# A change to a kernel

A Trainium2 kernel in raw Bass. Each change is traced through the code before it is run; then its result is given, and at the end why.

## The inputs

From the reference program:

~~~python
kernel_name = 'mk_flamingo_gated_d4_seqx_r8_8a6472'
~~~

The reference program's inputs, by name, type and shape:

~~~text
x: float32 [4, 512, 128]
ctx_1024: float32 [4, 77, 128]
mask_BxSxS2_bk0: bool [4, 512, 77]
mask_Bx1x1xS2_bf1: bool [4, 1, 1, 77]
g_xattn: float32 [4]
g_ffn: float32 [4]
L0_xattn_Wq: float32 [128, 128]
L0_xattn_bq: float32 [128]
L0_xattn_Wk: float32 [128, 128]
L0_xattn_bk: float32 [128]
L0_xattn_Wv: float32 [128, 128]
L0_xattn_bv: float32 [128]
L0_xattn_Wo: float32 [128, 128]
L0_xattn_bo: float32 [128]
L0_ffn_router_w: float32 [128, 8]
L0_ffn_router_b: float32 [8]
L0_ffn_expert_w: float32 [8, 128, 128]
L0_ffn_expert_b: float32 [8, 128]
L1_xattn_Wq: float32 [128, 128]
L1_xattn_Wk: float32 [128, 128]
L1_xattn_Wv: float32 [128, 128]
L1_xattn_gq: float32 [128]
L1_xattn_bq: float32 [128]
L1_xattn_gk: float32 [128]
L1_xattn_bk: float32 [128]
L1_xattn_gv: float32 [128]
L1_xattn_bv: float32 [128]
L1_ffn_gate_w: float32 [8, 128]
L1_ffn_wg: float32 [8, 512, 128]
L1_ffn_bg: float32 [8, 512]
L1_ffn_wi: float32 [8, 512, 128]
L1_ffn_bi: float32 [8, 512]
L1_ffn_wo: float32 [8, 128, 512]
L1_ffn_bo: float32 [8, 128]
L2_xattn_Wq: float32 [128, 1024]
L2_xattn_bq: float32 [1024]
L2_xattn_Wk: float32 [128, 1024]
L2_xattn_bk: float32 [1024]
L2_xattn_Wv: float32 [128, 1024]
L2_xattn_bv: float32 [1024]
L2_xattn_Wo: float32 [1024, 128]
L2_xattn_bo: float32 [128]
L2_ffn_g1: float32 [128]
L2_ffn_Wq: float32 [128, 128]
L2_ffn_Wdkv: float32 [128, 64]
L2_ffn_Wuk: float32 [64, 128]
L2_ffn_Wuv: float32 [64, 128]
L2_ffn_Wo: float32 [128, 128]
L2_ffn_g2: float32 [128]
L2_ffn_gate_w: float32 [128, 8]
L2_ffn_w1: float32 [8, 128, 256]
L2_ffn_w2: float32 [8, 256, 128]
L3_xattn_w_q: float32 [128, 128]
L3_xattn_b_q: float32 [128]
L3_xattn_w_k: float32 [128, 128]
L3_xattn_b_k: float32 [128]
L3_xattn_w_v: float32 [128, 128]
L3_xattn_b_v: float32 [128]
L3_xattn_w_o: float32 [128, 128]
L3_xattn_b_o: float32 [128]
L3_ffn_Wp1: float32 [128, 128]
L3_ffn_bp1: float32 [128]
L3_ffn_Wp2: float32 [128, 8]
L3_ffn_bp2: float32 [8]
L3_ffn_W1: float32 [8, 128, 256]
L3_ffn_b1: float32 [8, 256]
L3_ffn_W2: float32 [8, 256, 128]
L3_ffn_b2: float32 [8, 128]
L3_ffn_Wo: float32 [128, 128]
L3_ffn_bo: float32 [128]
~~~

## The kernel

This version passes the check below. Parts that the changes do not touch are left out, as marked.

~~~python
import numpy as np
import concourse.bass as bass
from concourse import mybir
from contextlib import ExitStack
F32 = mybir.dt.float32
BF16 = mybir.dt.bfloat16
F16 = mybir.dt.float16
I32 = mybir.dt.int32
U8 = mybir.dt.uint8
ALU = mybir.AluOpType
ACT = mybir.ActivationFunctionType
AX = mybir.AxisListType
B, S, D = 4, 512, 128
KEYS = 77
H, HD = 16, 8
HD2 = 64
P = 128
TB = S // P
NT = B * TB
HK = H * KEYS
RG = 4
GK = H // RG * KEYS
CK = B * KEYS
NC = -(-HK // P)
LAST = HK - (NC - 1) * P
E = 8
# ... lines 27 to 30 left out
VE = HD + 1
HALF = 4
PIECES = 3
BANK = 512
# ... lines 35 to 49 left out
X0, F0, X1, F1, X2, MLA, MOE, X3, F3 = range(9)
KV1 = 2
ROUNDS = {X0: 1, F0: 1, X1: 2, F1: 1, X2: 1, MLA: 2, MOE: 1, X3: 1, F3: 1}
# ... lines 53 to 55 left out
ROUND0 = {s: before(ROUNDS, s, KV1) + (KV1 if s == X1 else 0) for s in range(9)}
TURN0 = {s: before(TURNED, s, 1) + (1 if s == X1 else 0) + (B - 1 if s == X0 else 0) for s in range(9)}
X_NEW = {X0: NT, F0: NT, X1: NT, F1: 2 * B, X2: NT, MLA: B, MOE: NT * E, X3: NT, F3: B}
XNEW0 = {s: 2 + sum(X_NEW[i] for i in range(s)) for s in range(10)}
# ... lines 60 to 66 stand in the diff
WARM = {MLA: 8, F3: 6}
FOLDS = 3 * H
BY_DVE = FOLDS // 3
EARLY = 3
# ... lines 71 to 76 stand in the diff
LEAD = 8
LAG = 5
RINGS = 3
HOLD = 4
# ... lines 81 to 83 left out
VROW = H * 2 * VE
VCOLS = TB * VROW + 2 * (16 - VE)
def extra(k):
    for name, every, offset, first, count in (("keys", 16, -20, 1, B), ("queries", 16, -18, 1, B), ("values", 16, -6, 0, B),
                                              ("turn", 4, -3, 0, QUADS), ("out", 8, 15, 0, UNITS),
                                              ("mix", 16, 24, 0, B), ("write", 16, 27, 0, B),
                                              ("rows", 16, 35, 0, 2), ("rows", 16, 32, 2, 3), ("rows", 16, 35, 3, B),
                                              ("route", 16, 38, 0, 2), ("route", 16, 44, 2, 3), ("route", 16, 38, 3, B)):
# ... lines 92 to 105 left out
class Tile:
    def __init__(self, g, u, k):
        self.k = k
        self.n = k if g is None else g * u + k
        self.group = k // TB if g is None else (g + k // TB if u == TB else None)
    def slot(self, m):
        return self.k % m
def skewed_loop(eng, steps, total, unroll):
# ... lines 114 to 128 left out
class Chain:
    def __init__(self, eng, sem, base=0):
        self.eng, self.sem, self.base, self.k = eng, sem, base, 0
    def link(self, ins):
        self.k += 1
# ... lines 134 to 140 stand in the diff
          ("1gw", E), ("1bo", D), ("below", P), ("lane", P), ("step", NT), ("tile", SLOTS),
          ("order", K2 * NT), ("row", 1), ("spare", SLOTS), ("again", E * NT), ("one", 1)],
# ... lines 143 to 157 left out
def build(nc, x_in, packed, w_ffn1, w_moe, w_mla, split2, w_ffn3, rope, mask1, mask3, normed1, sums1, out):
    ctx = ExitStack()
    with ctx:
        def sb(name, shape, dt=F32):
            return ctx.enter_context(nc.sbuf_tensor(name, shape, dt))
        def sem(name):
            return ctx.enter_context(nc.semaphore(name))
        W = sb("W", [P, PACKED])
        def w(name, rows=P):
            a, n = PLACE[name]
            return W[0:rows, a:a + n]
        x = sb("x", [P, NT, D])
        FT = sb("FT", [P, B * S])
# ... lines 171 to 174 left out
        KBD = sb("KBD", [P, B, HK])
        KBG = KBD[:, :, :].rearrange("p b n -> p (b n)")[:, 0:B * GK].rearrange("p (b n) -> p b n", b=B)
        VW = sb("VW", [P, B, NC, D])
        VBD = sb("VBD", [P, HK])
        att = sb("att", [P, 4, HK])
        PT = sb("PT", [P, 2, NC, P])
# ... lines 181 to 184 left out
        identb = sb("identb", [P, P], BF16)
        cmaskb = sb("cmaskb", [P, HK], BF16)
        tg = sb("tg", [P, 8])
# ... lines 188 to 191 left out
        rstd = sb("rstd", [P, NT])
        rrms = sb("rrms", [P, NT])
# ... lines 194 to 201 stand in the diff
        chosen = sb("chosen", [P, B], I32)
        r_s = PT[:, 0, 0:TB, :]
# ... lines 204 to 211 left out
        VBD_at = (VBD[:, :], att[:, 3, :])
        VBD0_at = VBD_at + (C[:, HK:2 * HK], C[:, 2 * HK:3 * HK])
        KBD_flat = KBD[:, :, :].rearrange("p b n -> p (b n)")
# ... lines 215 to 227 left out
        W1E = U[:, :].rearrange("p (e n) -> p e n", e=E)
# ... lines 229 to 235 stand in the diff
        PT_flat = PT[:, :, :, :].rearrange("p a c n -> p (a c n)")
        mask3_f = PT_flat[:, 0:CK]
# ... lines 238 to 258 left out
        src_row, dst_row, owner = (VBD[:, 704 + k * SLOTS:704 + (k + 1) * SLOTS].bitcast(I32) for k in range(3))
        W1M = U[:, 0:E * HID2].rearrange("p (e n) -> p e n", e=E)
# ... lines 261 to 267 stand in the diff
        oT_s = C[:, 2 * B * S:2 * B * S + S]
# ... lines 269 to 295 left out
        ps = ctx.enter_context(nc.psum_tensor("ps", [P, 8, BANK], F32))
# ... lines 297 to 302 left out
        s_stats, s_aggr, s_ve, s_rstd, s_xn = map(sem, ("stats_done", "aggregated", "var_eps", "rstd_done", "normed"))
        turned, turned_sb = sem("turned"), sem("turned_copied")
        x_new = sem("x_new")
# ... lines 306 to 309 left out
        q_ps, q_sb = sem("q_ps"), sem("q_sb")
        side_ps, side_sb, offset_set = sem("side_ps"), sem("side_sb"), sem("offset_set")
        rot_ps, rope_chain, roped = sem("rot_ps"), sem("rope_chain"), sem("roped")
        y_set, tables_set, scratch = sem("y_set"), sem("tables_set"), sem("scratch")
        kv_ps, kv_sb, kv_chain = sem("kv_ps"), sem("kv_sb"), sem("kv_chain")
        kbd, vbd, vw_ps, vw_sb, vw_bo = map(sem, ("kbd_done", "vbd_done", "vw_ps", "vw_sb", "vw_bo"))
        fold_ps, fold_act, fold_dve = sem("fold_ps"), sem("fold_act"), sem("fold_dve")
        ctx_sb = sem("ctx_projected")
# ... lines 318 to 323 stand in the diff
        diag_set, pv_ps, oT_sb, m_rec = map(sem, ("diag_set", "pv_ps", "oT_sb", "m_rec"))
        first_ps, k_flat, q_flat, k_chain, q_chain, k_split, q_split = map(
# ... lines 326 to 332 stand in the diff
        pol, pol_sb, sel_done, sel_chain = sem("pol"), sem("pol_sb"), sem("sel_done"), sem("sel_chain")
        h3_ps, h3_sb, r3_ps, r3_sb, o3_ps = map(sem, ("h3_ps", "h3_sb", "r3_ps", "r3_sb", "o3_ps"))
# ... lines 335 to 344 left out
        rows_in = [sem(f"rows_in{b}") for b in range(B)]
# ... lines 346 to 348 left out
        def tiles_before(s):
            return LAYER[s] * NT
        def wait(eng, sm, value):
            if isinstance(value, int) and value <= 0:
                return
            eng.wait_ge(sm, value)
# ... lines 355 to 362 left out
        def batch(t, b):
            v = t[:, bass.ds(b, 1)]
            return v.rearrange("p b n -> p (b n)") if len(v.shape) == 3 else v.rearrange("p b c n -> p (b c n)")
        def heads(a):
            return a.rearrange("p (h k) -> p h k", k=KEYS)
        def by_group(a):
            return a.rearrange("p (g h k) -> p g h k", g=RG, k=KEYS)
        def group_scores(s):
            if s == X2:
                return heads(flat[:, 0:HK])
            return ps[:, 0:RG, 0:GK].rearrange("p g (h k) -> p g h k", k=KEYS)
        def over_group_keys(a):
            return a.rearrange("p (g h) -> p g h", g=RG).unsqueeze(3).to_broadcast([P, RG, H // RG, KEYS])
        SPLIT = H - 6
        def over_keys(a):
            return a.unsqueeze(2).to_broadcast([P, H, KEYS])
# ... lines 379 to 387 left out
        def folded(u):
            h, k = fold_of(u)
# ... lines 390 to 395 stand in the diff
            return READS[name, n]
        def probabilities(n, g):
            return homes[4 * (n % 2) + g]
        def starts(eng, s):
            if s > X0:
                eng.wait_ge(x_new, XNEW0[s])
        block = ctx.enter_context(nc.Block())
        @block.sync
        def _(sp):
# ... lines 405 to 446 left out
            def stack(side, n):
                b, c = divmod(n, 4)
                sp.wait_ge((k_spilled, q_spilled)[side], 16 * (b + 1))
                for i in range(PIECES):
                    for j in range(PIECES):
# ... lines 452 to 458 stand in the diff
                if n < HOLD:
                    sp.wait_ge(rows_zero, 2 * (n + 1))
                else:
                    sp.wait_ge(kq_ps, WAYS * TB * (n - HOLD + 1))
# ... lines 463 to 467 left out
            sp.wait_ge(x_new, XNEW0[MOE])
# ... lines 469 to 476 left out
        def _(pe):
            mm = pe.matmul
            ident = w("ident")
# ... lines 480 to 515 left out
            def turn_weights(n):
                pe.wait_ge(w_ready, n + 1)
                pe.transpose(ps[:, 2, 0:P], w_all[:, :, :].rearrange("p t e -> p (t e)"), ident).then_inc(wT_ps, 1)
            def weighted_bias(n):
                pe.wait_ge(tables_set, 3)
                pe.wait_ge(wT_sb, n + 1)
                for b in range(B):
                    rows = slice(TB * E * b, TB * E * (b + 1))
                    mm(ps[:, 2 + b, :], wT_s[rows, :], bias_rows[n][rows, :], start=True, stop=True).then_inc(wb_ps, 1)
# ... lines 525 to 535 stand in the diff
            def keys_values(s, part=None):
                if s in (X0, X3):
# ... lines 538 to 540 left out
                    if part in (0, None):
                        mm(ps[:, k0, 0:CK], w(f"{l}wk"), w("ctxT"), start=True, stop=True).then_inc(kv_ps, 1)
                    if part in (1, None):
                        mm(ps[:, k0 + 1, 0:CK], w(f"{l}wv"), w("ctxT"), start=True, stop=True).then_inc(kv_ps, 1)
# ... lines 545 to 555 left out
                else:
                    pe.wait_ge(out_sb, SLOTS)
                    pe.wait_ge(wo_set, SLOTS)
                    for u in range(FOLDS):
# ... lines 560 to 564 left out
                        lhs = (w("2wqT")[rows, c * D:(c + 1) * D],
# ... lines 566 to 579 left out
            def cross(s):
                n0 = tiles_before(s)
                def score(t):
# ... lines 583 to 588 left out
                    if s == X2:
                        for c in range(3):
# ... lines 591 to 593 left out
                            if causal:
                                m = mm(flat[:, a:z], identb[:, :], cmaskb[:, a:z], start=False, stop=True)
                    else:
# ... lines 597 to 607 stand in the diff
                    if isinstance(t.n, int) and t.n == 0 and s in FOLD:
                        pe.wait_ge(vw_sb, (FOLD[s] + 1) * B + 1)
                    if s == X1 and t.n == 0:
                        pe.wait_ge(turned_sb, TURN0[X1] + 2 * B + 1)
                    for k in range(3):
                        pe.wait_ge(probsT, t.n * 3 + 3 * n0 + k + 1)
                        if s == X0 and k == 1 and 1 <= t.n <= 2 * PARTS:
                            pe.wait_ge(side_sb, side_piece(t.n - 1) + 1)
                        for c in range(4 * k, min(4 * k + 4, NC)):
                            m = P if c < NC - 1 else LAST
                            q = pe.transpose(ps[0:m, (3 if s == X2 else 4) + k, (c % 4) * P:(c % 4 + 1) * P],
                                             att[:, 2 + t.slot(2), c * P:c * P + m], ident)
                        q.then_inc(probsT_ps, 1)
# ... lines 621 to 639 stand in the diff
                        for c in range(4 * k, min(4 * k + 4, NC)):
# ... lines 641 to 643 left out
                    q.then_inc(attn_out, 1)
                if s != X2:
# ... lines 646 to 660 stand in the diff
                x0 = XNEW0[MOE]
# ... lines 662 to 927 left out
            def score(step, way):
# ... lines 929 to 935 stand in the diff
            def score_by_key(step, j):
                n, g = divmod(step, WAYS)
# ... lines 938 to 940 left out
                wait(pe, kq_exp, t - RINGS + 1)
                rows = SIGNS + PIECES * WAYS
                mm(ps[:, 2 * (t % RINGS) + 1, 0:S - j * P], keys[0:rows, n % HOLD, g, j * P:(j + 1) * P],
                   queries[0:rows, n % HOLD, g, j * P:S], start=True, stop=True).then_inc(kq_ps, 1)
            def weigh(n, j):
# ... lines 946 to 990 left out
            def q3(b):
                turned_copied(X3, b)
                pe.wait_ge(q_sb, b + B)
                mm(ps[:, 6, :], w("3wq"), xT_at[b % 2], start=True, stop=True).then_inc(q_ps, 1)
            def rotate(b):
                pe.wait_ge(q_sb, b + B + 1)
                wait(pe, roped, b - 1)
                mm(ps[:, 7 if b == B - 1 else 4 + b % 2, :], w("rot"), FT[:, b * S:(b + 1) * S], start=True, stop=True)\
                    .then_inc(rot_ps, 1)
            pe.wait_ge(extra_read, read("route", B - 1))
# ... lines 1001 to 1020 stand in the diff
            pe.wait_ge(pol_sb, 1)
# ... lines 1022 to 1047 left out
        def _(act):
            go = act.activation
            ident = w("ident")
# ... lines 1051 to 1062 left out
            def copy_vw(b, k0):
                vw = VW[:, b, :, :].rearrange("p c n -> p (c n)")
                go(vw[:, 0:4 * D], ps[:, k0, :], ACT.Copy)
                go(vw[:, 4 * D:8 * D], ps[:, k0 + 1, :], ACT.Copy)
                go(vw[:, 8 * D:9 * D], ps[:, k0 + 2, 0:D], ACT.Copy)
# ... lines 1068 to 1074 stand in the diff
                    b_ = w(f"{LAYER[s]}b")
                    k_to, v_to = (kT_s, vT_s) if s == X0 else (k3_s, v3_s)
                    k0 = 0 if s == X0 else 2
                    act.wait_ge(*((ld["a"], 16) if s == X0 else (ld["e"], 32)))
                    if part in (0, None):
                        act.wait_ge(kv_ps, KV_PS0[s] + 1)
                        go(k_to, ps[:, k0, 0:CK], ACT.Identity, bias=b_[:, 1:2]).then_inc(kv_sb, 1)
# ... lines 1082 to 1098 left out
            def cross(s, scale):
                n0 = tiles_before(s)
                k0 = 3 if s == X2 else 4
                def stage(t):
                    act.wait_ge(scores, t.n + n0 + 1)
                    q = FT[:, bass.ds(t.n * P, P)]
                    if s == X1:
                        go(qs[:, t.slot(2), :], q, ACT.Copy, scale=HD ** -0.5).then_inc(staged, 1)
                    else:
                        go(qs[:, t.slot(2), :], q, ACT.Copy).then_inc(staged, 1)
                def exponent(t):
# ... lines 1110 to 1122 left out
                    act.wait_ge(probsT_ps, t.n * 3 + 3 * n0 + 3)
                    go(att[:, 2 + t.slot(2), :], att[:, t.slot(2), :], ACT.Exp, scale=scale).then_inc(expd, 1)
                def evacuate(t):
                    act.wait_ge(attn_out, t.n + n0 + 1)
                    for k in range(3):
                        act.wait_ge(probsT_ps, t.n * 3 + 3 * n0 + k + 7)
                        if k < 2:
                            go(PT[:, t.slot(2), 4 * k:4 * k + 4, :].rearrange("p c n -> p (c n)"), ps[:, k0 + k, :],
                               ACT.Copy).then_inc(probsT, 1)
# ... lines 1132 to 1140 stand in the diff
                        act.wait_ge(turned_sb, TURN0[X1] + 2 * B + 1)
                if s == X0:
                    return stage, evacuate, exponent
                if s == X1:
                    def stage_next(t):
                        if not isinstance(t.n, int) or t.n >= 2:
# ... lines 1147 to 1161 stand in the diff
            def copy_wT(n):
                act.wait_ge(wT_ps, n + 1)
                go(wT_s, ps[:, 2, 0:P], ACT.Copy).then_inc(wT_sb, 1)
# ... lines 1165 to 1194 left out
                def weigh(j):
                    act.wait_ge(out_ps, j + 1)
                    act.wait_ge(weight_set, j + 1)
                    if j >= SENT:
                        act.wait_ge(sent[j % SENT], 16 * (j // SENT))
                    go(result[:, j % SENT, :], ps[:, 6 + j % 2, 0:D], ACT.Copy, scale=weight[:, j % RING:j % RING + 1])\
                        .then_inc(out_sb, 1)
# ... lines 1202 to 1394 left out
            def exponent(step, j):
                n, g = divmod(step, WAYS)
                t = WAYS * step + j
                if g == 0 and j == 0:
                    wait(act, pv_ps, n - 1)
                act.wait_ge(kq_ps, t + 1)
                go(probabilities(n, g)[:, j * S:j * S + S - j * P], ps[:, 2 * (t % RINGS) + 1, 0:S - j * P], ACT.Exp)\
                    .then_inc(kq_exp, 1)
# ... lines 1403 to 1424 left out
            def turned_x3(b):
# ... lines 1426 to 1428 left out
                go(xT_at[b % 2], ps[:, 7 if b % 2 == 0 else 3, :], ACT.Copy).then_inc(turned_sb, 1)
# ... lines 1430 to 1450 stand in the diff
                turned_copy(F3, b, 0, [(FT[:, cols(b)], None, None)])
            act.wait_ge(pol, 1)
            go(hp_s[:, :], ps[:, 6, 0:B], ACT.Gelu, bias=w("bp1")).then_inc(pol_sb, 1)
            def gelu3(t):
                sl = t.slot(2)
                wait(act, r3_ps, t.n - 1)
# ... lines 1457 to 1467 left out
        def _(pool):
# ... lines 1469 to 1471 left out
            def root(n, b, var=ve, out=rstd, rounds=1):
                pool.wait_ge(s_ve, n + 1)
                at = slice(b * TB, (b + 1) * TB)
                tt(out[:, at], var[:, at], minus_half[:, :], ALU.pow).then_inc(s_rstd, rounds)
# ... lines 1476 to 1480 left out
            def roots(s, k=0):
                for b in range(B):
                    root(ROUND0[s] + k * B + b, b)
# ... lines 1484 to 1487 left out
            def cross(s):
                n0 = tiles_before(s)
                def normalize(t):
                    pool.wait_ge(recip, t.n + n0 + 1)
                    p = heads(att[:, 2 + t.slot(2), :])
                    tt(p, p, over_keys(ri[:, t.slot(2), :]), ALU.mult).then_inc(probs, 1)
                skewed_loop(pool, [(normalize, 0)], NT, TB)
# ... lines 1495 to 1651 left out
            root(ROUND0[MOE] + B - 1, B - 1)
            starts(pool, MOE)
# ... lines 1654 to 1662 stand in the diff
                                       -NEG, NEG, ALU.mult, ALU.add)
            t.then_inc(tables_set, 1)
            pool.wait_ge(kv_chain, 7)
            for b in range(B):
                t = tt(KBG[:, b, :].rearrange("p (h k) -> p h k", k=KEYS),
# ... lines 1668 to 1675 stand in the diff
            v = nc.vector
            tt, ts, stt = v.tensor_tensor, v.tensor_scalar, v.scalar_tensor_tensor
            def moments(n, src, b, rms=None, rows=P, of_rows=None):
# ... lines 1679 to 1709 left out
            def rows_of(t, b):
                return lambda i: t[:, b * TB + i, :]
# ... lines 1712 to 1743 left out
            def cross(s):
# ... lines 1745 to 1755 left out
                def largest(t):
                    if s in (X1, X2):
                        src = heads(att[:, t.slot(2), :])
                        dve.wait_ge(scores_read, t.n + (LAYER[s] - 1) * NT + 2)
                    else:
                        src = group_scores(s)
                        dve.wait_ge(scores, t.n + n0 + 3)
                        dve.wait_ge(expd, t.n + n0 + 1)
                    top = mx[:, t.slot(2), :]
                    if s not in (X1, X2):
                        top = top.rearrange("p (g h) -> p g h", g=RG)
                    v.tensor_reduce(top, src, AX.X, ALU.max, negate=s == X1).then_inc(rowmax, 1)
                def shift(t):
                    a = heads(att[:, t.slot(2), :])
                    dve.wait_ge(rowmax, t.n + n0 + 1)
                    if s == X1:
                        tt(a[:, 0:SPLIT, :], a[:, 0:SPLIT, :], over_part(mx[:, t.slot(2), 0:SPLIT]), ALU.add).then_inc(shifted, 1)
                    elif s == X2:
                        tt(a, a, over_keys(mx[:, t.slot(2), :]), ALU.subtract).then_inc(shifted, 1)
                    else:
                        tt(by_group(att[:, t.slot(2), :]), group_scores(s), over_group_keys(mx[:, t.slot(2), :]),
                           ALU.subtract).then_inc(shifted, 1)
# ... lines 1778 to 1782 left out
                def invert(t):
                    dve.wait_ge(rowsum, t.n + n0 + 1)
                    dve.wait_ge(probs, t.n + n0 + 1)
                    v.reciprocal(ri[:, t.slot(2), :], rs[:, t.slot(2), :]).then_inc(recip, 1)
                def early_moments(t):
                    if isinstance(t.n, int) and 0 <= t.n - (NT - TB) < EARLY:
                        b = t.n - (NT - TB)
                        dve.wait_ge(x_new, XNEW0[s] + (b + 1) * TB)
# ... lines 1791 to 1794 left out
                def update(t):
                    dve.wait_ge(attn_out, t.n + n0 + 3)
# ... lines 1797 to 1812 stand in the diff
                one = lambda k: G[:, 3, :, k:k + 1]
                wide_ = lambda a: a.to_broadcast([P, NT, E])
                desc = w("desc").unsqueeze(1).to_broadcast([P, NT, E])
# ... lines 1816 to 2056 left out
            v.tensor_copy(identb[:, :], w("ident")).then_inc(bf_done, 1)
# ... lines 2058 to 2164 left out
            def largest(step, way):
                n, g = divmod(step, WAYS)
                t, i = WAYS * step + way, TB - 1 - way
                if g == 0 and way == 0:
                    wait(dve, nm_split, n - 1)
                dve.wait_ge(qk_ps, t + 1)
                wait(dve, qk_max, t - 1)
                z = (i + 1) * P
                v.tensor_tensor_reduce(unused[t % 2][:, 0:z], ps[:, 2 * (t % RINGS), 0:z], visible[:, S - z:S], -1.0, -NEG,
                                       ALU.add, ALU.min, nm[:, n % 2, g, i:i + 1]).then_inc(qk_max, 1)
# ... lines 2175 to 2220 left out
            def rope3(b):
                dve.wait_ge(rot_ps, b + 1)
                roping.link(tt(rope_a, FT[:, cols(b)], cosT, ALU.mult))
                roping.link(tt(rope_b, ps[:, 7 if b == B - 1 else 4 + b % 2, :], sinT, ALU.mult))
                tt(FT[:, cols(b)], rope_a, rope_b, ALU.add).then_inc(roped, 1)
                dve.wait_ge(roped, b + 1)
            rope3(0)
# ... lines 2228 to 2234 stand in the diff
            moments_of_x(F3, EARLY)
            for b in range(B):
                normed(ROUND0[F3] + b, None, rows_of(x, b), rows_of(y, b), b)
            for b in range(B):
                yb = y[:, b * TB:(b + 1) * TB, :]
                dve.wait_ge(turned, TURN0[F3] + b + 2)
                tt(yb, yb, bo3[:, :].unsqueeze(1).to_broadcast([P, TB, D]), ALU.add).then_inc(y_set, 1)
# ... lines 2242 to 2263 left out
            def finish(t):
                dve.wait_ge(o3_ps, t.n + 1)
                xb, yb = x[:, t.n * TB:(t.n + 1) * TB, :], y[:, t.n * TB:(t.n + 1) * TB, :]
                c.link(stt(yb, ps[:, 3, :].rearrange("p (i d) -> p i d", d=D), 0.3, yb, ALU.mult, ALU.add))
                stt(xb, yb, tg[:, 7:8], xb, ALU.mult, ALU.add).then_inc(x_new, 1)
# ... lines 2269 to 2271 left out
def _rows(v, n=P):
    out = np.zeros((P, v.size), v.dtype)
    out[:n] = v
    return out
def _pad(a):
# ... lines 2277 to 2282 stand in the diff
    rot = np.zeros((P, P), f)
# ... lines 2284 to 2288 left out
    two = lambda a: a.reshape(8, P, D).transpose(1, 0, 2).reshape(P, 8 * D)
# ... lines 2290 to 2295 stand in the diff
        "ctxT": i["ctx_1024"].reshape(CK, D).T,
        "0wq": i["L0_xattn_Wq"].T, "0wk": i["L0_xattn_Wk"].T, "0wv": i["L0_xattn_Wv"].T, "0wo": i["L0_xattn_Wo"].T,
# ... lines 2298 to 2304 left out
        "1gw": i["L1_ffn_gate_w"].T, "1bo": np.tile(i["L1_ffn_bo"], (P // E, 1)),
# ... lines 2306 to 2318 left out
        "mwo": i["L2_ffn_Wo"], "mg": np.stack([i["L2_ffn_g1"], i["L2_ffn_g2"]], 1), "mgw": i["L2_ffn_gate_w"],
# ... lines 2320 to 2326 stand in the diff
    order = [n for items in GROUPS.values() for n, _ in items]
    for n in order:
        assert v[n].shape == (P, PLACE[n][1]), (n, v[n].shape)
    return np.ascontiguousarray(np.concatenate([v[n] for n in order], 1))
# ... lines 2331 to 2333 left out
    at = np.array([HD * h + r // WAYS % HD for r, h in enumerate(head_of)])
# ... lines 2335 to 2385 left out
~~~

## The check

Each version is built for the chip and then run in the instruction-level simulator with its race detector on. The run must end, and the outputs must be finite and agree with the reference within bounds. A version can fail by a data race, a semaphore race, a deadlock, NaN or inf, wrong values, a read of memory that it has not written, or a refusal by the build. The simulator fills memory that was never written with NaN and refuses most reads of bytes that still belong to an earlier tile.

## Change 1, to the kernel above

~~~diff
--- before.py
+++ after.py
@@ -60,7 +60,9 @@
 LAYER = {X0: 0, X1: 1, X2: 2, X3: 3}
 KV_PS0 = {X0: 0, X1: 2, X2: 3, X3: 3 + H}
 KV_SB0 = {X0: 0, X3: 3}
-FOLD = {X0: 0, X3: 1}
+FOLD = {X0: 0}
+NARROW = (X3,)
+BLOCKS0 = {X0: 0, X3: B}
 KEYED = {X0: 0, X1: 1, X3: 2}
 SHARES = [(h, r, min(KEYS, r + P - (h * KEYS + r) % P)) for h in range(H)
           for r in (0, P - h * KEYS % P) if r < KEYS]
@@ -71,6 +73,8 @@
 HALVES = 2 * B
 PARTS = 5
 AHEAD = 2
+REST = GK - 2 * P
+SLOTS_OF_SCORES = 3
 UNIT0 = 2
 Q1_BANK = (2, 3, 6, 7)
 UNITS, QUADS, WAYS = 2 * B, 4 * B, 4
@@ -134,7 +138,7 @@
         ins.then_inc(self.sem, 1)
         self.eng.wait_ge(self.sem, self.base + self.k)
 GROUPS = {
-    "a": [("ident", P), ("hm", H), ("hg", H // RG), ("desc", E), ("gates", 8), ("ctxT", CK),
+    "a": [("ident", P), ("hm", H), ("hg", H // RG), ("ones", 3 * 32), ("desc", E), ("gates", 8), ("ctxT", CK),
           ("0wq", D), ("0wk", D), ("0wv", D), ("0wo", D), ("0b", 3), ("0bo", D)],
     "k": [("1wq", D), ("1wkv", 2 * D), ("1gb", 4), ("1gv", 2 * D)],
     "b": [("0we", E * D), ("0eb", D), ("0rw", E), ("0rb", E),
@@ -194,8 +198,8 @@
         minus_half = sb("minus_half", [P, TB])
         offset = sb("offset", [P, NT])
         mx = sb("mx", [P, 2, H])
-        rs = sb("rs", [P, 2, H])
-        ri = sb("ri", [P, 2, H])
+        ri2 = sb("ri2", [P, 2, 2, H])
+        rs, ri = ri2[:, 0, :, :], ri2[:, 1, :, :]
         rec = sb("rec", [P, TB, RG, 2])
         w_all = sb("w_all", [P, NT, E])
         hp_s = sb("hp_s", [P, B])
@@ -229,7 +233,13 @@
         KBD_flat = KBD[:, :, :].rearrange("p b n -> p (b n)")
         VW_flat = VW[:, :, :, :].rearrange("p b c n -> p (b c n)")
         k3_s, v3_s, kA_s, kB_s = (KBD_flat[:, 3 * HK + k * CK:3 * HK + (k + 1) * CK] for k in range(4))
-        VBD3_at = VBD_at + (KBD_flat[:, HK:2 * HK], KBD_flat[:, 2 * HK:3 * HK])
+        VBG = VBD[:, :].rearrange("p (b n) -> p b n", b=B)
+        VN = VW_flat[:, 0:B * 3 * P].rearrange("p (b c n) -> p b c n", b=B, c=3)
+        ORS = VW_flat[:, 1536:1536 + 2 * BANK].rearrange("p (a n) -> p a n", a=2)
+        onT = VW_flat[:, 2560:2560 + 4 * P].rearrange("p (a n) -> p a n", a=2)
+        inverse = VW_flat[:, 3072:3072 + 4 * P].rearrange("p (a n) -> p a n", a=2)
+        PTR = VW_flat[:, 3584:3584 + 2 * BANK].rearrange("p (a n) -> p a n", a=2)
+        share = cmaskb[:, 0:P]
         xn1 = KBD_flat[:, 0:NT * ROW].rearrange("p (t d) -> p t d", d=ROW)
         kv_rows = [KBD_flat[0:KEYS, 2100 + r * TB * D:2100 + (r + 1) * TB * D].rearrange("p (t d) -> p t d", d=D)
                    for r in range(KV1)]
@@ -261,7 +271,7 @@
         W2M = U[:, E * HID2:2 * E * HID2].rearrange("p (e j d) -> p e j d", e=E, d=D)
         W3F = U[:, 4096:4096 + E * SEL].rearrange("p (e n) -> p e n", e=E)
         mneg = C[:, 0:NT * KEYS].rearrange("p (t k) -> p t k", k=KEYS)
-        rope_a, rope_b = PT[:, 0, 4:8, :].rearrange("p c n -> p (c n)"), PT[:, 1, 0:4, :].rearrange("p c n -> p (c n)")
+        rope_a, rope_b = att[:, 3, 0:S], att[:, 3, S:2 * S]
         nb3 = C[:, 0:B * HK // 2].bitcast(BF16).rearrange("p (b n) -> p b n", b=B)
         c_s = C[:, 0:B * S]
         o_s = C[:, B * S:2 * B * S].rearrange("p (t d) -> p t d", d=D)
@@ -318,6 +328,7 @@
         staged, scores, scores_read, rowmax, shifted = map(sem, ("q_staged", "scores", "scores_read", "rowmax", "shifted"))
         expd, rowsum, recip, probs, probsT_ps, probsT, attn_out = map(
             sem, ("exp_done", "rowsum", "recip", "probs", "probsT_ps", "probsT", "attn_out"))
+        n_weighed, n_sumsT, n_spread, x_biased = map(sem, ("n_weighed", "n_sumsT", "n_spread", "x_biased"))
         mla_ps, mla_sb, zeros_set, ones_set, mask_set = map(sem, ("mla_ps", "mla_sb", "zeros_set", "ones_set", "mask_set"))
         extra_ps, extra_read = sem("extra_ps"), sem("extra_read")
         qk_ps, qk_max, kq_ps, kq_exp = map(sem, ("qk_ps", "qk_max", "kq_ps", "kq_exp"))
@@ -326,7 +337,6 @@
             sem, ("first_ps", "k_flat", "q_flat", "k_chain", "q_chain", "k_split", "q_split"))
         k_spilled, q_spilled, rows_zero, nm_chain, nm_split, neg_set = map(
             sem, ("k_spilled", "q_spilled", "rows_zero", "nm_chain", "nm_split", "neg_set"))
-        stacked = [sem(f"stacked{r}") for r in range(HOLD)]
         e0_ps, e0_scaled, e0_added, e0_pair, e0_half, e0_chain = map(
             sem, ("e0_ps", "e0_scaled", "e0_added", "e0_pair", "e0_half", "e0_chain"))
         up_ps, silu, gated, down_ps = map(sem, ("up_ps", "silu", "gated", "down_ps"))
@@ -390,6 +400,14 @@
             return (KBD[:, :, :], C[:, :].rearrange("p (b n) -> p b n", b=B), VWT)[k][:, :, h * KEYS:(h + 1) * KEYS]
         def attended(s, t):
             return ps[:, 6 + t.slot(2), 0:D] if s == X2 else ps[:, 7, t.slot(2) * D:(t.slot(2) + 1) * D]
+        def tail_bank(q):
+            return 6 + q % 2
+        def sums_by_query(q):
+            return ps[:, 0, GK + q % 2 * 2 * H:GK + q % 2 * 2 * H + 2 * H]
+        def pair_at(bank):
+            return ps[:, bank:bank + 2, BANK - P:BANK]
+        def rows_of_group(g):
+            return slice(32 * g, 32 * g + 32)
         def put(name, n):
             return NTH[name, n] + 1
         def read(name, n):
@@ -452,7 +470,7 @@
                         at = HD * (PIECES * i + j)
                         src = split2[side, b, (i, j)[side], 32 * c:32 * c + 32, :].rearrange("(d g) n -> d g n", g=WAYS)
                         sp.dma_start((keys, queries)[side][at:at + HD, n % HOLD, :, :], src)\
-                            .then_inc(stacked[n % HOLD], 16)
+                            .then_inc(rows_in[n % HOLD], 16)
             spill(1, 0)
             spill(0, 0)
             for n in range(QUADS):
@@ -525,11 +543,11 @@
             def fold_values(s, wo, b):
                 n = FOLD[s] * B + b
                 pe.wait_ge(vbd, n + 1)
-                pe.wait_ge(vw_sb, n + (3 if s == X0 else 1))
+                pe.wait_ge(vw_sb, n + 3)
                 for c in range(NC):
                     m = P if c < NC - 1 else LAST
                     to = ps[0:m, fold_bank(s, b) + c // 4, (c % 4) * D:(c % 4 + 1) * D]
-                    t = mm(to, (VBD_at if s == X0 else VBD3_at)[b][:, c * P:c * P + m], wo, start=True, stop=c > 0)
+                    t = mm(to, VBD_at[b][:, c * P:c * P + m], wo, start=True, stop=c > 0)
                     if c == 0:
                         t = mm(to, ident, w(f"{LAYER[s]}bo"), start=False, stop=True)
                 t.then_inc(vw_ps, 1)
@@ -597,11 +615,7 @@
                         for g in range(RG):
                             rows = slice(32 * g, 32 * g + 32)
                             m = mm(ps[:, g, 0:GK], qs[rows, t.slot(2), :], batch(KBG, t.group)[rows, :],
-                                   start=True, stop=s != X3)
-                        if s == X3:
-                            for g in range(RG):
-                                m = mm(ps[:, g, 0:GK], identb[:, :], batch(nb3, t.group)[:, g * GK:(g + 1) * GK],
-                                       start=False, stop=True)
+                                   start=True, stop=True)
                     m.then_inc(scores, 1)
                 def turn_probs(t):
                     pe.wait_ge(probs, t.n + n0 + 3)
@@ -621,19 +635,11 @@
                 def late_fold(t):
                     if s == X1 and t.n + 2 < B:
                         turn_q1(t.n + 2)
-                    if s == X3 and t.n == 0:
-                        rotate(B - 1)
-                        pe.wait_ge(roped, B - 1)
-                        pe.wait_ge(q_sb, 2 * B)
-                    if s == X3 and t.n + 2 < B:
-                        fold_values(s, w(f"{LAYER[s]}wo"), t.n + 2)
                 def product(t):
                     if s == X0 and t.n in (0, 2 * TB, 3 * TB):
                         pe.wait_ge(side_sb, side_piece(PARTS * (t.n // TB - 1) - 1) + 1 if t.n else side_query(3) + 1)
                     if s == X1 and t.n == 0:
                         pe.wait_ge(values_in, 16 * len(SHARES))
-                    if s == X3 and t.n == 0:
-                        pe.wait_ge(roped, B)
                     pe.wait_ge(x_new, t.n + XNEW0[s] - (1 if s == X2 else 0))
                     for k in range(3):
                         pe.wait_ge(probsT, t.n * 3 + 3 * n0 + k + 4)
@@ -646,15 +652,96 @@
                     pe.wait_ge(kbd, KEYED[s] + 1)
                 if s == X2:
                     pe.wait_ge(vw_bo, 1)
-                elif s == X3:
-                    pe.wait_ge(vw_sb, FOLD[s] * B + 3)
-                if s == X2:
                     pe.wait_ge(bf_done, 2)
-                if s == X3:
-                    pe.wait_ge(tables_set, 4)
                 if s == X0:
                     return score, product, turn_probs
                 skewed_loop(pe, [(score, 0), (late_fold, 0), (product, 3), (turn_probs, 2)], NT, TB if s == X2 else NT)
+            def value_blocks(s, b):
+                pe.wait_ge(vbd, BLOCKS0[s] + B)
+                if b == 3:
+                    pe.wait_ge(vw_sb, BLOCKS0[s] + 4)
+                bank = b % 3
+                for c in range(2):
+                    pe.transpose(ps[:, bank, c * P:(c + 1) * P], VBG[:, b, c * P:(c + 1) * P], ident)
+                pe.transpose(ps[0:REST, bank, 2 * P:3 * P], VBG[:, b, 2 * P:GK], ident).then_inc(vw_ps, 1)
+            def narrow(s):
+                n0, m0 = tiles_before(s), NT * NARROW.index(s)
+                def score(t):
+                    b = t // TB
+                    if t % TB == 0:
+                        pe.wait_ge(roped, b + 1)
+                    wait(pe, shifted, n0 + t + 1)
+                    for g in range(RG):
+                        rows = rows_of_group(g)
+                        mm(ps[:, g, 0:GK], FT[rows, t * P:(t + 1) * P], KBG[rows, b, :], start=True, stop=False)
+                    for g in range(RG):
+                        rows = rows_of_group(g)
+                        m = mm(ps[:, g, 0:GK], share[rows, :], nb3[rows, b, g * GK:(g + 1) * GK], start=False, stop=True)
+                    m.then_inc(scores, 1)
+                def turn_piece(t, k):
+                    p = 3 * (n0 + t) + k
+                    if k == 0:
+                        pe.wait_ge(expd, n0 + t + 3)
+                    wait(pe, probsT, p + 2)
+                    e = att[:, t % SLOTS_OF_SCORES, :]
+                    if k < 2:
+                        for i in range(4):
+                            at = (2 * k + i // 2) * GK + i % 2 * P
+                            q = pe.transpose(ps[:, 4 + p % 2, i * P:(i + 1) * P], e[:, at:at + P], ident)
+                    else:
+                        for g in range(RG):
+                            q = pe.transpose(ps[0:REST, 4 + p % 2, g * P:(g + 1) * P], e[:, g * GK + 2 * P:(g + 1) * GK], ident)
+                    q.then_inc(probsT_ps, 1)
+                def weigh(t):
+                    q, i = divmod(t, 2)
+                    if t == 0:
+                        pe.wait_ge(vw_sb, BLOCKS0[s] + B + 3)
+                    for a in range(2):
+                        for c in range(3):
+                            pe.wait_ge(probsT, 3 * (n0 + t) + (5 if c < 2 else 6))
+                            for g in range(RG):
+                                m = P if c < 2 else REST
+                                lhs = VN[0:m, t // TB, c, rows_of_group(g)] if a == 0 else w("ones")[0:m, 32 * c:32 * c + 32]
+                                z = mm(ps[rows_of_group(g), tail_bank(q), (2 * a + i) * P:(2 * a + i + 1) * P], lhs,
+                                       PT[:, t % 2, 2 * g + c, :] if c < 2 else PTR[0:REST, t % 2, g * P:(g + 1) * P],
+                                       start=c == 0, stop=c == 2)
+                    z.then_inc(n_weighed, 1)
+                def turn_sums(q):
+                    pe.wait_ge(rowsum, n0 + 2 * q + 2)
+                    for i in range(2):
+                        z = mm(sums_by_query(q)[:, i * H:(i + 1) * H], ORS[:, q % 2, (2 + i) * P:(3 + i) * P],
+                               ident.rearrange("p (h d) -> p h d", d=HD)[:, :, 0], start=True, stop=True)
+                    z.then_inc(n_sumsT, 1)
+                def turn_inverse(q):
+                    pe.wait_ge(staged, n0 + 2 * q + 2)
+                    for i in range(2):
+                        z = pe.transpose(pair_at(2)[:, i, :], inverse[:, q % 2, i * P:(i + 1) * P], ident)
+                    z.then_inc(n_spread, 1)
+                def project(q):
+                    pe.wait_ge(probs, n0 + 2 * q + 4)
+                    for i in range(2):
+                        z = mm(pair_at(0)[:, i, :], onT[:, q % 2, i * P:(i + 1) * P], w(f"{LAYER[s]}wo"), start=True, stop=True)
+                    z.then_inc(attn_out, 2)
+                pe.wait_ge(kbd, KEYED[s] + 1)
+                pe.wait_ge(tables_set, 5)
+                for k in range(NT + 5):
+                    if k < NT:
+                        score(k)
+                    if k == 0:
+                        rotate(B - 1)
+                    if k >= 5 and k % 2 == 1:
+                        turn_inverse((k - 5) // 2)
+                    if 0 <= k - 2 < NT:
+                        weigh(k - 2)
+                    if 0 <= k - 1 < NT:
+                        turn_piece(k - 1, 0)
+                        turn_piece(k - 1, 1)
+                    if k >= 6 and k % 2 == 0:
+                        project((k - 6) // 2)
+                    if k >= 3 and k % 2 == 1 and (k - 3) // 2 < NT // 2:
+                        turn_sums((k - 3) // 2)
+                    if 0 <= k - 1 < NT:
+                        turn_piece(k - 1, 2)
             def experts():
                 units = E * J2
                 per = E * TB
@@ -929,7 +1016,7 @@
                 n, g = divmod(step, WAYS)
                 t, i = WAYS * step + way, TB - 1 - way
                 if g == 0 and way == 0:
-                    pe.wait_ge(stacked[n % HOLD], 16 * 2 * PIECES * PIECES * (n // HOLD + 1))
+                    pe.wait_ge(rows_in[n % HOLD], 48 + 16 * 2 * PIECES * PIECES * (n // HOLD + 1))
                 wait(pe, qk_max, t - RINGS + 1)
                 mm(ps[:, 2 * (t % RINGS), 0:(i + 1) * P], queries[0:STACK, n % HOLD, g, i * P:(i + 1) * P],
                    keys[0:STACK, n % HOLD, g, 0:(i + 1) * P], start=True, stop=True).then_inc(qk_ps, 1)
@@ -1001,20 +1088,20 @@
             turn_x3(0)
             turn_x3(1)
             q3(0)
-            pe.wait_ge(kv_chain, 5)
-            fold_values(X3, w("3wo"), 0)
+            for b in range(3):
+                value_blocks(X3, b)
             starts(pe, X3)
             rotate(0)
             q3(1)
             turn_x3(2)
             rotate(1)
-            fold_values(X3, w("3wo"), 1)
+            value_blocks(X3, 3)
             q3(2)
             turn_x3(3)
             rotate(2)
             q3(3)
             pe.wait_ge(turned_sb, TURN0[X3] + B + 1)
-            cross(X3)
+            narrow(X3)
             prepare(F3, None)
             pe.wait_ge(turned_sb, TURN0[F3] + B + 1)
             mm(ps[:, 6, 0:B], w("wp1"), FT[:, S - 1:B * S:S], start=True, stop=True).then_inc(pol, 1)
@@ -1068,7 +1155,7 @@
                 return go(vw[0:LAST, 9 * D:10 * D], ps[0:LAST, k0 + 2, D:2 * D], ACT.Copy)
             def fold_values(s, b):
                 n = b + FOLD[s] * B
-                act.wait_ge(vw_ps, n + (5 if s == X0 else 3))
+                act.wait_ge(vw_ps, n + 5)
                 copy_vw(b, fold_bank(s, b)).then_inc(vw_sb, 1)
             def keys_values(s, part=None):
                 if s in (X0, X3):
@@ -1132,9 +1219,6 @@
                         else:
                             go(PT[:, t.slot(2), 8, :], ps[:, k0 + 2, 0:P], ACT.Copy)
                             go(PT[0:LAST, t.slot(2), 9, :], ps[0:LAST, k0 + 2, P:2 * P], ACT.Copy).then_inc(probsT, 1)
-                def late_fold(t):
-                    if s == X3 and isinstance(t.n, int) and t.n + 2 < B:
-                        fold_values(s, t.n + 2)
                 def last_queries(t):
                     if isinstance(t.n, int) and t.n == 1:
                         queries1(B - 1)
@@ -1147,15 +1231,40 @@
                             stage(t)
                     steps = [(stage_next, -1), (evacuate, 3), (exponent, 1), (last_queries, 0)]
                     return stage, lambda: skewed_loop(act, steps, NT, TB)
-                def stage_last(t):
-                    if isinstance(t.n, int) and t.n == TB - 1:
-                        act.wait_ge(roped, B)
-                    if not isinstance(t.n, int) or t.n >= 2:
-                        stage(t)
-                if s == X3:
-                    steps = [(stage_last, -1), (evacuate, 3), (exponent, 1), (late_fold, 0)]
-                    return stage, lambda: skewed_loop(act, steps, NT, TB)
                 skewed_loop(act, [(stage, 0), (evacuate, 3), (exponent, 1)], NT, TB)
+            def value_blocks(s, b):
+                act.wait_ge(vw_ps, BLOCKS0[s] + b + 5)
+                go(VN[:, b, 0:2, :].rearrange("p c n -> p (c n)"), ps[:, b % 3, 0:2 * P], ACT.Copy)
+                go(VN[0:REST, b, 2, :], ps[0:REST, b % 3, 2 * P:3 * P], ACT.Copy).then_inc(vw_sb, 1)
+            def narrow(s, scale):
+                n0, m0 = tiles_before(s), NT * NARROW.index(s)
+                def exponent(t):
+                    act.wait_ge(shifted, n0 + t + 2)
+                    e = att[:, t % SLOTS_OF_SCORES, :]
+                    go(e, e, ACT.Exp, scale=scale).then_inc(expd, 1)
+                def take_sums(q):
+                    act.wait_ge(n_weighed, m0 + 2 * q + 2)
+                    if q >= 2:
+                        act.wait_ge(probs, n0 + 2 * q)
+                    go(ORS[:, q % 2, :], ps[:, tail_bank(q), :], ACT.Copy).then_inc(rowsum, 2)
+                def evacuate(t, k):
+                    p = 3 * (n0 + t) + k
+                    if t >= 2:
+                        act.wait_ge(n_weighed, m0 + t - 1)
+                    act.wait_ge(probsT_ps, p + 7)
+                    if k < 2:
+                        go(PT[:, t % 2, 4 * k:4 * k + 4, :].rearrange("p c n -> p (c n)"), ps[:, 4 + p % 2, :], ACT.Copy)\
+                            .then_inc(probsT, 1)
+                    else:
+                        go(PTR[0:REST, t % 2, :], ps[0:REST, 4 + p % 2, :], ACT.Copy).then_inc(probsT, 1)
+                for k in range(1, NT + 3):
+                    if k - 1 < NT:
+                        exponent(k - 1)
+                    if k >= 3 and k % 2 == 1:
+                        take_sums((k - 3) // 2)
+                    if k - 1 < NT:
+                        for piece in range(3):
+                            evacuate(k - 1, piece)
             def gate_exp(n, chain, src, dst):
                 act.wait_ge(gate_chain, chain)
                 go(dst, src, ACT.Exp).then_inc(exp_gate, 1)
@@ -1430,21 +1539,18 @@
             def queries3(b):
                 act.wait_ge(q_ps, 2 * B + b + 1)
                 go(FT[:, cols(b)], ps[:, 6, :], ACT.Identity, bias=w("3b")[:, 0:1]).then_inc(q_sb, 1)
-            stage3, last_cross = cross(X3, HD ** -0.5)
             turned_x3(0)
             turned_x3(1)
             queries3(0)
-            fold_values(X3, 0)
+            for b in range(3):
+                value_blocks(X3, b)
             queries3(1)
             turned_x3(2)
-            fold_values(X3, 1)
+            value_blocks(X3, 3)
             queries3(2)
-            act.wait_ge(roped, 1)
-            stage3(Tile(None, TB, 0))
             turned_x3(3)
             queries3(3)
-            stage3(Tile(None, TB, 1))
-            last_cross()
+            narrow(X3, HD ** -0.5)
             starts(act, F3)
             go(hp_s[:, :], w("gates")[:, 0:B], ACT.Gelu)
             for b in range(B):
@@ -1654,9 +1760,12 @@
             pool.wait_ge(w_ready, 4)
             pool.wait_ge(kv_sb, KV_SB0[X3] + 2)
             for b in range(B):
-                tt(heads(VBD3_at[b]), v3_s[:, b * KEYS:(b + 1) * KEYS].unsqueeze(1).to_broadcast([P, H, KEYS]),
-                   over_keys(w("hm")), ALU.mult).then_inc(vbd, 1)
+                tt(VBG[:, b, :].rearrange("p (h k) -> p h k", k=KEYS),
+                   v3_s[:, b * KEYS:(b + 1) * KEYS].unsqueeze(1).to_broadcast([P, H // RG, KEYS]),
+                   w("hg").unsqueeze(2).to_broadcast([P, H // RG, KEYS]), ALU.mult).then_inc(vbd, 1)
+            pool.memset(share, 1.0 / 32).then_inc(tables_set, 1)
             pool.wait_ge(ld["e"], 32)
+            pool.tensor_scalar(w("3bo"), w("3bo"), tg[:, 3:4], None, ALU.mult).then_inc(x_biased, 1)
             for b in range(B):
                 t = pool.tensor_scalar(heads(nb3[:, b, :]),
                                        mask3_u8[:, b * KEYS:(b + 1) * KEYS].unsqueeze(1).to_broadcast([P, H, KEYS]),
@@ -1668,8 +1777,22 @@
                        k3_s[:, b * KEYS:(b + 1) * KEYS].unsqueeze(1).to_broadcast([P, H // RG, KEYS]),
                        w("hg").unsqueeze(2).to_broadcast([P, H // RG, KEYS]), ALU.mult)
             t.then_inc(kbd, 1)
-            roots(X3)
-            cross(X3)
+            def spread_inverse(s):
+                for q in range(NT // 2):
+                    pool.wait_ge(recip, tiles_before(s) + 2 * q + 2)
+                    pool.tensor_copy(inverse[:, q % 2, :].rearrange("p (i h d) -> p i h d", i=2, d=HD),
+                                     ri2[:, q % 2, :, :].unsqueeze(3).to_broadcast([P, 2, H, HD])).then_inc(staged, 2)
+            def add_bias(s, b):
+                pool.wait_ge(s_xn, TB * (ROUND0[s] + b + 1))
+                pool.wait_ge(x_biased, 1)
+                xb = x[:, b * TB:(b + 1) * TB, :]
+                tt(xb, xb, w(f"{LAYER[s]}bo").unsqueeze(1).to_broadcast([P, TB, D]), ALU.add).then_inc(x_biased, 1)
+            for b in range(B):
+                root(ROUND0[X3] + b, b)
+                if b >= 1:
+                    add_bias(X3, b - 1)
+            add_bias(X3, B - 1)
+            spread_inverse(X3)
             roots(F3)
         @block.vector
         def _(dve):
@@ -1797,16 +1920,54 @@
                     xt = x[:, bass.ds(t.n, 1), :].rearrange("p t d -> p (t d)")
                     stt(xt, attended(s, t), tg[:, LAYER[s]:LAYER[s] + 1], xt, ALU.mult, ALU.add)\
                         .then_inc(x_new, 1)
-                def last_rope(t):
-                    if s == X3 and isinstance(t.n, int) and t.n == 0:
-                        rope3(B - 1)
                 if s == X1:
                     steps = [(add_to_scores, 0), (largest, 0), (total, 1), (invert, 1), (shift, 0)]
                 elif s == X2:
                     steps = [(add_to_scores, 0), (total, 1), (largest, 0), (invert, 1), (shift, 0)]
                 else:
                     steps = [(largest, 0), (shift, 0), (total, 1), (invert, 1)]
-                skewed_loop(dve, steps + [(last_rope, 0), (update, 3), (early_moments, 3)], NT, TB)
+                skewed_loop(dve, steps + [(update, 3), (early_moments, 3)], NT, TB)
+            def narrow(s):
+                n0, m0 = tiles_before(s), NT * NARROW.index(s)
+                def largest(t):
+                    dve.wait_ge(scores, n0 + t + 3)
+                    v.tensor_reduce(mx[:, t % 2, :].rearrange("p (g h) -> p g h", g=RG), group_scores(s), AX.X, ALU.max)\
+                        .then_inc(rowmax, 1)
+                def shift(t):
+                    dve.wait_ge(rowmax, n0 + t + 1)
+                    if t >= SLOTS_OF_SCORES:
+                        dve.wait_ge(probsT_ps, 3 * (n0 + t - SLOTS_OF_SCORES + 1) + 6)
+                    tt(by_group(att[:, t % SLOTS_OF_SCORES, :]), group_scores(s), over_group_keys(mx[:, t % 2, :]),
+                       ALU.subtract).then_inc(shifted, 1)
+                def invert(q):
+                    dve.wait_ge(n_sumsT, m0 // 2 + q + 1)
+                    v.reciprocal(ri2[:, q % 2, :, :].rearrange("p i h -> p (i h)"), sums_by_query(q)).then_inc(recip, 2)
+                def scale(q):
+                    dve.wait_ge(n_spread, m0 // 2 + q + 1)
+                    tt(onT[:, q % 2, :].rearrange("p (i n) -> p i n", i=2), pair_at(2),
+                       ORS[:, q % 2, 0:2 * P].rearrange("p (i n) -> p i n", i=2), ALU.mult).then_inc(probs, 2)
+                def update(q):
+                    dve.wait_ge(attn_out, n0 + 2 * q + 4)
+                    if q % 2 == 0:
+                        dve.wait_ge(x_biased, q // 2 + 2)
+                    xt = x[:, 2 * q:2 * q + 2, :]
+                    stt(xt, pair_at(0), tg[:, LAYER[s]:LAYER[s] + 1], xt, ALU.mult, ALU.add).then_inc(x_new, 2)
+                for k in range(NT + 6):
+                    if k >= 7 and k % 2 == 1:
+                        update((k - 7) // 2)
+                    if k >= 6 and k % 2 == 0 and (k - 6) // 2 < NT // 2:
+                        scale((k - 6) // 2)
+                    if k >= 4 and k % 2 == 0 and (k - 4) // 2 < NT // 2:
+                        invert((k - 4) // 2)
+                    if k < NT:
+                        largest(k)
+                        shift(k)
+                    if k == 0:
+                        rope3(B - 1)
+                    if 0 <= k - NT < EARLY:
+                        b = k - NT
+                        dve.wait_ge(x_new, XNEW0[s] + (b + 1) * TB)
+                        moments(ROUND0[s + 1] + b, rows_of(x, b), b)
             def gate(s, n, base, tanh):
                 c = Chain(dve, gate_chain, base)
                 g = lambda k: G[:, k, :, :]
@@ -2228,7 +2389,7 @@
             normed_x3(B - 1)
             rope3(1)
             rope3(2)
-            cross(X3)
+            narrow(X3)
             starts(dve, F3)
             ts(bo3[:, :], w("3fbo"), 0.3, None, ALU.mult).then_inc(y_set, 1)
             dve.wait_ge(y_set, 1)
@@ -2277,6 +2438,12 @@
     out = np.zeros((P, a.shape[1]), a.dtype)
     out[:a.shape[0]] = a
     return out
+def _same_head(first, row, n=P):
+    out = np.zeros((P, 32), np.float32)
+    for r in range(n):
+        h = (first + r) // KEYS
+        out[row + r, h * HD:(h + 1) * HD] = 1.0
+    return out
 def _pack(i):
     f = np.float32
     ident = np.eye(P, dtype=f)
@@ -2290,6 +2457,7 @@
     v = {
         "ident": ident,
         "hg": (np.arange(P)[:, None] // HD % (H // RG) == np.arange(H // RG)[None, :]).astype(f),
+        "ones": np.concatenate([_same_head(0, 0), _same_head(P, 0), _same_head(2 * P, 0, REST)], 1),
         "hm": (np.arange(P)[:, None] // HD == np.arange(H)[None, :]).astype(f),
         "desc": np.tile(np.arange(E, 0, -1, dtype=f), (P, 1)),
         "gates": _rows(np.concatenate([i["g_xattn"], i["g_ffn"]])),
@@ -2320,7 +2488,7 @@
         "mcm": diag,
         "3wq": i["L3_xattn_w_q"], "3wk": i["L3_xattn_w_k"], "3wv": i["L3_xattn_w_v"], "3wo": i["L3_xattn_w_o"],
         "3b": np.stack([i["L3_xattn_b_q"], i["L3_xattn_b_k"], i["L3_xattn_b_v"]], 1),
-        "3bo": _rows(i["L3_xattn_b_o"], KEYS), "rot": rot,
+        "3bo": _rows(i["L3_xattn_b_o"]), "rot": rot,
         "wp1": i["L3_ffn_Wp1"], "bp1": i["L3_ffn_bp1"][:, None], "wp2": i["L3_ffn_Wp2"], "bp2": _rows(i["L3_ffn_bp2"]),
         "3fwo": i["L3_ffn_Wo"], "3fbo": _rows(i["L3_ffn_bo"]),
     }
~~~

### Trace

1. The diff, hunk by hunk.
- Constants: FOLD loses X3. NARROW, BLOCKS0, REST = 308-256 = 52 and a score ring of 3 are new.
- Packed input: "ones" (96 columns) is added and "3bo" is filled on all rows.
- SBUF views: rs and ri become halves of ri2. VBG, VN, ORS, onT, inverse, PTR and share are new views. rope_a and rope_b move from PT to att[:, 3].
- Semaphores: n_weighed, n_sumsT, n_spread and x_biased are added. The four `stacked` go away and rows_in takes over with a base of 48.
- PSUM: tail banks are 6 and 7, sums_by_query is in bank 0, pair_at(0) in banks 0-1, pair_at(2) in banks 2-3.
- X3 on PE, ACT, Pool and DVE: `cross` is replaced by `narrow`, value blocks, spread_inverse and add_bias.

2. Do the views fit? VW_flat has 4*10*128 = 5120 columns. VN ends at 1536, ORS at 2560, onT at 3072, inverse at 3584 and PTR at 4608. VBG needs 4*308 = 1232 = HK. rope_b ends at 1024 of 1232. No two of these views overlap. Packed data grows by 384 bytes, and the total cannot be formed from the printed lines.

3. rows_in replaces stacked: the wait is `48 + 16*18*(n//4+1)`. The three earlier DMAs per semaphore that the 48 implies are left out, so this stays unjudged.

4. Value blocks: `VBG[:, b, ...]` is transposed into bank b%3. Block 3 reuses bank 0 after `vw_sb >= BLOCKS0+4`, that is 3 + one block, consistent with the base in ACT's copy order. The third chunk writes and copies 52 rows, and weigh reads VN and PTR with m = 52, so no unwritten row is read.

5. Mask: `share` is 1/32 in bf16 and the contraction covers 32 rows of nb3. If mask rows are equal across partitions, this reproduces the mask. Row tile g writes only bank g, so different row tiles never share a bank. tables_set rises to 5 through the new memset. The start=False pass follows the start=True pass in bank g, and no other matmul to these banks lies between them.

6. Weigh: group c=0 has start=True for columns (2a+i)*128, in quadrant g. The Trainium skill's PSUM page says this clears the whole bank's bits in that quadrant. Is an open sum lost? For each a, all three c finish before the next a begins, so only finished data loses its bits. The sums survive.

7. Counts, with n0 = 48.
- turn_piece p=144 waits probsT 146, while 147 is already reached. For p=147 it waits 149, which leaves the piece two earlier evacuated.
- ACT evacuates after probsT_ps p+7, matching base 6. From t=2 it waits n_weighed t-1, so weigh(t-2) has read the PT slot.
- take_sums(q) waits n_weighed 2q+2, then for q>=2 probs 48+2q, which covers scale(q-2). ORS is free.
- shift(3) waits probsT_ps 3*49+6, so tile 0's transposes have finished and its att slot is free.

8. Deadlock? Trip 3 on PE: score(3), weigh(1), pieces 0 and 1 of tile 2, turn_sums(0). ACT's trip 3 runs exponent(2), then take_sums(0), which needs weigh(1). DVE trip 4 inverts. Pool spreads, PE trip 5 turns the inverse, DVE trip 6 scales, PE trip 6 projects, DVE trip 7 updates. Last: project(7) is at k=20, scale(7) at DVE k=20 and update(7) at k=21, the final value of range(22). No cycle appears.

9. Arithmetic of the split. turn_piece stores group 2k+i//2, chunk i%2 at slot 4k+i = 2g+c, and weigh reads `2 * g + c`. The sums land at partition 32g+8h, and the strided identity picks one row per head. inverse repeats each head eight times, and onT multiplies the matching rows. "3bo" is scaled by tg[:, 3:4] and added once. update waits x_biased q//2+2, past add_bias of that batch. The values agree.

10. Banks shared between engines. DVE's `largest(k)` and `shift(k)` read `ps[:, 0:RG, 0:GK]`, banks 0-3, all 128 partitions. PE's `turn_inverse` writes `ps[:, 2:4, 384:512]`. The bytes differ, but the skill's PSUM page says two engines may not access one bank and quadrant at once, even at disjoint columns, and the hardware does not arbitrate. Is there an order between them?
At PE k=5: score(5) waits shifted for tile 4 and increments scores. Next, turn_inverse(0) waits only `staged >= n0+2`. That comes from Pool after recip of invert(0), which DVE issued in trip 4, before largest(4). So staged says nothing about tile 5. DVE meanwhile starts largest(5) on `scores >= n0+5+3`. Nothing orders its reads of banks 2 and 3 against the transposes.

11. The reverse direction at k=6: PE score(6) waits shifted for tile 5 and writes banks 0-3. DVE, right after shift(5), runs scale(0), which reads pair_at(2) after n_spread from PE trip 5. score(6) has no wait on probs. Both are released at about the same moment, on banks 2 and 3.

12. turn_sums(0) at k=3 writes bank 0 columns 308:340 after rowsum. shift(3) may still be reading bank 0, and the preceding expd wait covers only tile 2. project(0) at k=6 writes banks 0 and 1 after probs from scale(0), which precedes largest(6) on DVE. That pair is also open.

13. Does the surrounding code treat banks this way? `product` keeps `x_new, t.n + XNEW0[s] - (1 if s == X2 else 0)`. X0 and X1 halve bank 7 and hold for the update one tile back. X2, with separate banks 6 and 7, may run one tile further. Byte overlap alone would not require the stricter wait, so the earlier schedule separates engines per bank. The new one does not.

14. Weighing. Data flow, counts and views hold at byte level in the printed lines. What remains is PE writes against DVE reads in banks 0-3, unordered from trip 3 onward, and close in time at trips 5 and 6. The hidden parts (rows_in base, tenants of att[:, 3]) are a smaller doubt. The forecast is a PSUM bank conflict, reported as a data race. The reservation is that a detector comparing bytes only would let these accesses through.

Verdict before the run: it fails with a data race (chance of passing: 40 in 100).

### Result

The version deadlocked.

~~~text
DeadlockException: Deadlock detected!
simulate(): machine quiescent with 17 timeline(s) still parked — deadlock:
  Core 0: ACT waits for PE, PE waits for ACT.
  The program has branches, so an instruction said to be still to come may never run.
  Core 0: ACT is stuck at I-9550 (Activation, kernel.py:1237): vw_ps (Sem147) is 9 and must be >= 10. PE I-5789 (Matmult, kernel.py:666) would add 1, but come
~~~

## Trying a fix

ACT (line 1237) needs `vw_ps >= 10`, but it is 9. `BLOCKS0[s] + b + 5` equals 10 at b = 1. PE's line 666 owes the next increment; what PE awaits is cut off. The old X3 fold waited `n + 3`, 7 + b, so six increments precede X3. Blocks 0 to 2 make 9, and block 3 stands behind PE waits for ACT's later queries. The change set base 4 beside +5. The old `vw_sb` waits (5 + b per fold, 9 for all) likely mean base 5, so weigh's 11 exceeds the final 9: the same slip. A base of 2 gives 7 + b, 6 for bank reuse and 9 for weigh. `vbd` did rise by four before X3 (old wait 5 + b), so its wait must stay 8.

~~~diff
--- before.py
+++ after.py
@@ -63,5 +63,5 @@
 FOLD = {X0: 0}
 NARROW = (X3,)
-BLOCKS0 = {X0: 0, X3: B}
+BLOCKS0 = {X0: 0, X3: 2}
 KEYED = {X0: 0, X1: 1, X3: 2}
 SHARES = [(h, r, min(KEYS, r + P - (h * KEYS + r) % P)) for h in range(H)
@@ -658,5 +658,5 @@
                 skewed_loop(pe, [(score, 0), (late_fold, 0), (product, 3), (turn_probs, 2)], NT, TB if s == X2 else NT)
             def value_blocks(s, b):
-                pe.wait_ge(vbd, BLOCKS0[s] + B)
+                pe.wait_ge(vbd, 2 * B)
                 if b == 3:
                     pe.wait_ge(vw_sb, BLOCKS0[s] + 4)
~~~

ACT now awaits 7, 8, 9 and 10, each reached by its own block, and weigh awaits 9, which four copies reach. If the `vw_sb` base were 6, rotate's `q_sb` waits would still put the copies first. The remaining counts of narrow recount correctly where printed. The risk is a second fault behind the deadlock: PE writes against DVE reads in banks 0 to 3, if the detector works by bank, or a left-out tenant of a moved view. Chance of passing: 66 in 100.

The patched version failed with a data race.

~~~text
PsumBankConflict: PSUM bank conflict (core 0): PE WRITE(ps) and the earlier DVE READ(ps) both use PSUM bank 0, partitions 0-31, and nothing orders them: the earlier instruction is DVE instruction #1932 and engine PE is only synchronized with DVE instructions through #1930. Two engines may not access one 2048-byte PSUM bank within the same 32-partition quadrant at the same time, reads included and whether or not their bytes overlap (here partitions 0-127 on DVE and 0-127 on PE): the bank is one single-ported RAM per partition and the hardware does not arbitrate. On trn2 the NEFF runs to completion and NRT reports TRAINIUM_NC_ERROR_TYPE_PSUM_COLLISION (NRT_EXEC_COMPLETED_WITH_ERR, code 1004), a colliding read can return corrupted data and a colliding Activation or DVE write is mostly dropped; measured for every pairing of a PE write, an Activation read or write and a DVE read or write in one block, clean across quadrants and across banks. Order the two with a semaphore wait, or put them on different banks. (neuron-cc's scheduler fences such pairs, in a pass concourse does not run; Tile
~~~

### A second try, on top of the first

The run shows the first fault gone and one that it hid now visible. PE writes bank 0 with DVE #1932's read unordered; PE is synchronized through #1930. Likely these are `shift(2)` and `shift(3)`: `turn_sums(0)` at trip 3 follows only tile 2's `expd`. This is steps 10 to 12. Each extra write must wait for the current tile's shift, `n0 + k + 2` on base 1. Each `score(k)` must wait for DVE reads issued before `largest(k)`: `(k - 2) // 2` inverts, which follow the scales, and `(k - 5) // 2` updates. Past trip 15 no score carries those waits, so every extra write repeats them. Banks 4 to 7 are taken by other stages, so waits are the cure. No printed wait orders the first value blocks after MOE's last DVE reads either, so `starts` moves ahead.

~~~diff
--- before.py
+++ after.py
@@ -667,6 +667,15 @@
             def narrow(s):
                 n0, m0 = tiles_before(s), NT * NARROW.index(s)
+                def after_reads(k):
+                    if k >= 4:
+                        pe.wait_ge(recip, n0 + 2 * min((k - 2) // 2, NT // 2))
+                    if k >= 7:
+                        pe.wait_ge(x_new, XNEW0[s] + 2 * ((k - 5) // 2))
+                def after_shift(k):
+                    pe.wait_ge(shifted, n0 + min(k, NT - 1) + 2)
+                    after_reads(k)
                 def score(t):
                     b = t // TB
+                    after_reads(t)
                     if t % TB == 0:
                         pe.wait_ge(roped, b + 1)
@@ -709,4 +718,5 @@
                 def turn_sums(q):
                     pe.wait_ge(rowsum, n0 + 2 * q + 2)
+                    after_shift(2 * q + 3)
                     for i in range(2):
                         z = mm(sums_by_query(q)[:, i * H:(i + 1) * H], ORS[:, q % 2, (2 + i) * P:(3 + i) * P],
@@ -715,4 +725,5 @@
                 def turn_inverse(q):
                     pe.wait_ge(staged, n0 + 2 * q + 2)
+                    after_shift(2 * q + 5)
                     for i in range(2):
                         z = pe.transpose(pair_at(2)[:, i, :], inverse[:, q % 2, i * P:(i + 1) * P], ident)
@@ -720,4 +731,5 @@
                 def project(q):
                     pe.wait_ge(probs, n0 + 2 * q + 4)
+                    after_shift(2 * q + 6)
                     for i in range(2):
                         z = mm(pair_at(0)[:, i, :], onT[:, q % 2, i * P:(i + 1) * P], w(f"{LAYER[s]}wo"), start=True, stop=True)
@@ -1089,7 +1101,7 @@
             turn_x3(1)
             q3(0)
+            starts(pe, X3)
             for b in range(3):
                 value_blocks(X3, b)
-            starts(pe, X3)
             rotate(0)
             q3(1)
~~~

Every write to banks 0 to 3 in narrow now follows the DVE reads before it. No cycle appears: invert and scale at trip k need PE's trip k - 1, update needs the project of trip k - 1, and the shift needs only `score(k)` and older transposes. At trip 17 the updates awaited number six, at trip 20 seven. The risks are a left-out base of `shifted` or `x_new`, and a fault in later stages not yet reached. Chance of passing: 77 in 100.

The patched version passed the check.

The pass confirms the count base of 2 and the waits together; no part of the second try was tried alone, nor was it run on a chip. Every PE write to banks 0 to 3 in `narrow` now follows the DVE reads before it, which gives up their overlap. Moving `starts` guards against left-out MOE reads and is unproven. "Banks 4 to 7 are taken" is too strong: `take_sums` empties `tail_bank(q)`, which could hold the result of `project` if `project` also moved ahead of the `weigh` that reuses the bank and that `weigh` waited for the update.

## Why change 1 failed

A wait for at least a count is met only if that many increments can come before it, so a stage's threshold needs that stage's own starting count. The removed X3 offsets, two below X0's, kept that base. The second rule is the skill's PSUM page's: two engines may not use one bank and quadrant together. The old X3 path kept it by putting its results in bank 7, apart from the score banks, and by the `x_new` wait in `product`. A chip would hang on the first fault, and could collide on the second.

The trace in hindsight. Step 4 went wrong. It took `vw_sb >= BLOCKS0+4` as "3 + one block, consistent with the base in ACT's copy order" without deriving a base, and never tested `BLOCKS0[s] + b + 5`. With base 5, block 3's value 8 means three copies, not one.

Step 7 recounted other semaphores but neither `vw_ps` nor `vw_sb`. Step 8's "No cycle appears" began at trip 3, past the setup where the cycle lies and past `weigh(0)`. Step 14 repeated the error with "Data flow, counts and views hold". The verdict was right that the version fails, but named a data race where the run deadlocked.

Steps 10 to 12 named unordered PE and DVE use of banks 0 to 3. The second run bore this out on bank 0 once the counts were mended: the race was real and stood behind the deadlock. It also settled step 14's reservation, since the detector refuses a shared bank whether or not the bytes overlap. The patched version orders these pairs with waits.

To carry over. When a helper with a stage-dependent wait offset is replaced, derive each semaphore's starting count from the removed waits of that stage, then compare every new threshold with the increments reachable before it. A deadlock found first does not clear a race found by reading.
